# A change to a kernel

A Trainium2 kernel in raw Bass. Each change is traced through the code before it is run; then its result is given, and at the end why.

## The inputs

The reference program's inputs, by name, type and shape:

~~~text
L0_attn_x: float32 [32, 256, 128]
L0_attn_W_qkv: float32 [128, 384]
L0_attn_W_out: float32 [128, 128]
L0_ffn_router_w: float32 [8, 128]
L0_ffn_w1: float32 [128, 1536]
L0_ffn_w2: float32 [1536, 128]
~~~

## The kernel

This version passes the check below. Parts that the changes do not touch are left out, as marked.

~~~python
from contextlib import ExitStack
import numpy as np
import concourse.bass as bass
from concourse import mybir
F32 = mybir.dt.float32
F32R = mybir.dt.float32r
ALU = mybir.AluOpType
ACT = mybir.ActivationFunctionType
AX = mybir.AxisListType
B, T, D = 32, 256, 128
P = 128
RT = T // P
BG = 2
TG = BG * RT
NTOK = TG * P
NG = B // BG
NT = B * RT
HEADS, HD = 16, 8
HALF = HD // 2
WIDTHS = [128] * 4 + [256] * 4
EXP = len(WIDTHS)
WTOT = sum(WIDTHS)
# ... lines 23 to 37 stand in the diff
    def __add__(self, k):
        return Step(self.i, self.a, self.c + k, self.trips)
# ... lines 40 to 47 left out
    def value(self):
        return self.i * self.a + self.c
# ... lines 50 to 53 left out
def value(v):
    return v.value if isinstance(v, Step) else v
def due(v):
    assert (first(v) > 0) == (last(v) > 0)
    return first(v) > 0
def live(n):
    return first(n) >= 0 and last(n) < NG
def first_time(stream, n):
    return stream and not isinstance(n, Step) and n == 0
def done(n):
    if last(n) <= 0:
        return 0
    if first(n) >= NG:
        return NG
# ... lines 68 to 74 stand in the diff
    out = []
    for t in range(T_FIRST, T_LAST + 1, 2):
# ... lines 77 to 82 left out
def pipeline(eng, iteration):
    for t0, trips in runs():
        if trips == 1:
            for u in range(2):
                iteration(t0 + u, (t0 + u) % 2)
        else:
            with eng.Fori(0, trips) as i:
                for u in range(2):
                    iteration(Step(i, 2, t0 + u, trips), (t0 + u) % 2)
def constant_columns():
# ... lines 93 to 103 left out
    parts = {
# ... lines 105 to 112 left out
        "after": np.broadcast_to(EXP - 1 - np.arange(EXP)[None, :], (P, EXP)),
    }
    where, at = {}, 0
    for name, v in parts.items():
        where[name] = (at, at + v.shape[1])
# ... lines 118 to 124 stand in the diff
            return ctx.enter_context(nc.sbuf_tensor(name, shape, dt))
        def sem(name):
            return ctx.enter_context(nc.semaphore(name))
        FFN = ("f1", "f2")
        STREAMS = ("f1", "at", "f2")
        x_sb = sb("x_sb", [P, NT, D])
# ... lines 131 to 144 stand in the diff
        nx = {"f1": 2, "at": 1, "f2": 2}
        x_hi = {s: [sb(f"x_hi_{s}{u}", [P, NTOK], F32R) for u in range(nx[s])] for s in STREAMS}
        x_lo = {s: [sb(f"x_lo_{s}{u}", [P, NTOK], F32R) for u in range(nx[s])] for s in STREAMS}
# ... lines 148 to 154 left out
        ex = {s: sb(f"ex_{s}", [P, TG, EXP]) for s in FFN}
        prob = {s: sb(f"prob_{s}", [P, TG, EXP]) for s in FFN}
        geq = {s: sb(f"geq_{s}", [P, TG, EXP, EXP]) for s in FFN}
        ahead = {s: sb(f"ahead_{s}", [P, TG, EXP, EXP + 1]) for s in FFN}
        r1 = {s: sb(f"r1_{s}", [P, TG, EXP]) for s in FFN}
# ... lines 160 to 168 stand in the diff
        ka, kb = sb("ka", [P, TG, D]), sb("kb", [P, TG, D])
        ek = kb
        kf = sb("kf", [P, TG, D])
        v_sb = sb("v_sb", [P, TG, D + 1])
        kvm = sb("kvm", [P, BG, KVW])
# ... lines 174 to 180 left out
        ident = cc("ident")
# ... lines 182 to 185 left out
        same_head = cc("same_head").unsqueeze(1).to_broadcast([P, BG, D])
        in_head = cc("in_head").unsqueeze(1).to_broadcast([P, BG, HEADS])
        before = cc("before").rearrange("p (a b) -> p a b", a=EXP)
        after = cc("after")
# ... lines 190 to 203 stand in the diff
        s_bn = per("bn", STREAMS)
        s_mv = per("mv", STREAMS)
        s_ve = per("ve", STREAMS)
        s_rstd = per("rstd", STREAMS)
        s_nb = per("nb", STREAMS)
        s_xn = per("xn", STREAMS)
        s_t = per("t", STREAMS)
        s_xT = per("xT", STREAMS)
        s_hi = per("hi", STREAMS)
        s_lo = per("lo", STREAMS)
        s_logit = per("logit", FFN)
        s_ex = per("ex", FFN)
        s_rt = per("rt", FFN)
# ... lines 217 to 236 stand in the diff
        block = ctx.enter_context(nc.Block())
        @block.sync
        def _(sp):
            def load(n, u):
                if due((n - u) * 8):
                    sp.wait_ge(s_load[u], value((n - u) * 8))
# ... lines 243 to 275 stand in the diff
                pe.wait_ge(s_xn[s], value(n + 1))
                tp_free(t, pos)
# ... lines 278 to 283 stand in the diff
                pe.wait_ge(s_xT[s], value(n + 1))
                if first_time(s == "f1", n):
                    pe.wait_ge(s_router, 16)
                for k in range(TG):
                    i = mm(tp[:, k * P:(k + 1) * P], xT[s][:, k * P:(k + 1) * P], router_sb[:], start=True, stop=True)
                i.then_inc(s_logit[s], 1)
            def up(s, n, c, u, t):
                if not live(n):
                    return
                if c == 0:
                    pe.wait_ge(s_lo[s], value(n + 1))
# ... lines 295 to 339 stand in the diff
                return i
            def q_proj(n, rot, o):
                hi, lo = x_hi["at"][0][:], x_lo["at"][0][:]
                return split_product(o, [(wq_hi[:, rot, :], hi), (wq_hi[:, rot, :], lo), (wq_lo[:, rot, :], hi)])
            def q(n):
                if not live(n):
                    return
                pe.wait_ge(s_lo["at"], value(n + 1))
                if first_time(True, n):
                    pe.wait_ge(s_wa_lo, 1)
                if due(n):
                    pe.wait_ge(A["attn"], value(n))
                q_proj(n, 0, a0[:]).then_inc(A["q"], 1)
            def q_rotated(n):
                if not live(n):
                    return
                if due(n):
                    pe.wait_ge(A["atT"], value(n))
                q_proj(n, 1, a1[:]).then_inc(A["qr"], 1)
            def kv(n, b):
# ... lines 360 to 371 left out
                i.then_inc(A["kv"], 1)
            def state(n):
# ... lines 374 to 378 left out
                pe.wait_ge(A["v"], value(n * BG + BG))
# ... lines 380 to 384 left out
                i.then_inc(A["state"], 1)
            def attend(n):
# ... lines 387 to 396 left out
            def attn_transpose(n):
                if not live(n):
                    return
                pe.wait_ge(A["attn"], value(n + 1))
                for k in range(TG):
                    i = nc.tensor.transpose(a1[:, k * P:(k + 1) * P], attn[:, k, :], ident)
                i.then_inc(A["at"], 1)
            def out_proj(n):
# ... lines 405 to 409 left out
                for k in range(TG):
                    i = mm(a2[:, k * D:(k + 1) * D], attnT[:, k * P:(k + 1) * P], wout_sb[:], start=True, stop=True)
                i.then_inc(A["y"], 1)
            pe.wait_ge(s_con, 16)
# ... lines 414 to 438 stand in the diff
            fn = nc.scalar.activation
            act.dma_start(w1_raw, w1).then_inc(s_w1, 16)
# ... lines 441 to 449 stand in the diff
                act.wait_ge(s_nb[s], value(n + 1))
                if due(n):
                    act.wait_ge(s_t[s], value(n))
                for k in range(TG):
                    tile = x_sb[:, bass.ds(value(n * TG + k), 1), :].rearrange("p a d -> p (a d)")
                    i = fn(xn[s][:, k, :], tile, ACT.Identity, bias=nbias[s][:, k:k + 1], scale=rstd[s][:, k:k + 1])
                i.then_inc(s_xn[s], 1)
            def evacuate_x(s, n, t, pos):
# ... lines 458 to 464 stand in the diff
                fn(xT[s][:], tp[:], ACT.Copy).then_inc(s_xT[s], 1)
            def exp_logits(s, n):
                if not live(n):
                    return
                act.wait_ge(s_logit[s], value(n + 1))
                if due(n * RSTEPS):
# ... lines 471 to 487 stand in the diff
                    fn(eq[:], qa[:], ACT.Exp, bias=minus_one[:, 0:1]).then_inc(A["eq"], 1)
            def exp_k(n):
                if live(n):
                    act.wait_ge(A["xk"], value(n + 1))
                    fn(ek[:], ka[:], ACT.Exp, bias=minus_one[:, 0:1]).then_inc(A["ek"], 1)
            def copy_v(n):
                if not live(n):
                    return
                for b in range(BG):
                    act.wait_ge(A["kb"], value(n * BG + b + 1))
                    if b == 0:
                        if due(n):
                            act.wait_ge(A["state"], value(n))
                    src = (a2, a0)[b][:].rearrange("p (r c) -> p r c", r=RT)[:, :, D:2 * D]
                    fn(v_sb[:, b * RT:(b + 1) * RT, 0:D], src, ACT.Copy).then_inc(A["v"], 1)
            def copy_attnT(n):
                if live(n):
                    act.wait_ge(A["at"], value(n + 1))
# ... lines 506 to 534 stand in the diff
        def _(pool):
            gp = nc.gpsimd
# ... lines 537 to 542 stand in the diff
                if not live(n):
                    return
                pool.wait_ge(s_mv[s], value(n + 1))
                gp.tensor_tensor(ve[s][:], mv[s][:, :, 1], c_eps[:], ALU.add).then_inc(s_ve[s], 1)
                gp.tensor_tensor(nm[s][:], mv[s][:, :, 0], c_mone[:], ALU.mult).then_inc(s_ve[s], 1)
                pool.wait_ge(s_ve[s], value(n * 2 + 2))
                gp.tensor_tensor(rstd[s][:], ve[s][:], c_mhalf[:], ALU.pow).then_inc(s_rstd[s], 1)
                pool.wait_ge(s_rstd[s], value(n + 1))
                gp.tensor_tensor(nbias[s][:], nm[s][:], rstd[s][:], ALU.mult).then_inc(s_nb[s], 1)
            def low_part(s, n, par):
                if not live(n):
                    return
                u = par if nx[s] == 2 else 0
                pool.wait_ge(s_hi[s], value(n + 1))
                gp.tensor_tensor(x_lo[s][u][:], xT[s][:], x_hi[s][u][:].bitcast(F32), ALU.subtract).then_inc(s_lo[s], 1)
            def masked_comparison(s, n):
                if not live(n):
                    return
                pool.wait_ge(s_geq[s], value(n + 1))
# ... lines 562 to 618 stand in the diff
                h2 = D // 2
                v.tensor_copy(wq_hi[:, 0, :], wq)
                v.tensor_copy(wq_hi[:, 1, 0:h2], wq[:, h2:D])
                v.tensor_copy(wq_hi[:, 1, h2:D], wq[:, 0:h2])
                v.tensor_copy(wkv_hi[:], wkv).then_inc(s_wa_hi, 1)
                dve.wait_ge(s_wa_hi, 1)
# ... lines 625 to 627 left out
                v.tensor_tensor(wkv_lo[:], wkv, wkv_hi[:].bitcast(F32), ALU.subtract).then_inc(s_wa_lo, 1)
            def stats(s, n, par):
                if not live(n):
                    return
# ... lines 632 to 638 stand in the diff
                    dve.wait_ge(s_nb[s], value(n))
                dve.sem_inc(s_gate, 1)
                for k in range(TG):
                    tile = x_sb[:, bass.ds(value(n * TG + k), 1), :].rearrange("p a d -> p (a d)")
# ... lines 643 to 645 left out
                dve.sem_inc(s_gate, 1)
# ... lines 647 to 649 left out
            def high_part(s, n, par):
                if not live(n):
                    return
                u = par if nx[s] == 2 else 0
                dve.wait_ge(s_xT[s], value(n + 1))
                v.tensor_copy(x_hi[s][u][:], xT[s][:]).then_inc(s_hi[s], 1)
            def probabilities(s, n):
                if not live(n):
                    return
                dve.wait_ge(s_ex[s], value(n + 1))
                v.tensor_scalar(r1[s][:], ex[s][:], 1.0, None, ALU.add).then_inc(s_rt[s], 1)
# ... lines 661 to 667 left out
            def top_two(s, n):
# ... lines 669 to 676 left out
                v.tensor_tensor(r1[s][:], r1[s][:], r2[s][:], ALU.subtract).then_inc(s_rt[s], 1)
                dve.wait_ge(s_rt[s], value(n * RSTEPS + 5))
                v.scalar_tensor_tensor(chosen[s][:], r1[s][:], float(TOPK), prob[s][:], ALU.is_lt, ALU.mult) \
                    .then_inc(s_rt[s], 1)
                dve.wait_ge(s_rt[s], value(n * RSTEPS + 6))
# ... lines 682 to 713 stand in the diff
                    if due(n):
                        dve.wait_ge(A["qf"], value(n))
                    v.tensor_tensor(qa[:], a0[:].rearrange("p (b t) -> p b t", b=BG), cos_q, ALU.mult).then_inc(A["qa"], 1)
            def rope_q_sin(n):
                if not live(n):
                    return
                dve.wait_ge(A["qr"], value(n + 1))
                v.tensor_tensor(qb[:], a1[:].rearrange("p (b t) -> p b t", b=BG), sin_q, ALU.mult).then_inc(A["qb"], 1)
                dve.wait_ge(A["qb"], value(n + 1))
                v.scalar_tensor_tensor(qa[:], qa[:], 1.0, qb[:], ALU.add, ALU.add).then_inc(A["xq"], 1)
            def q_features(n):
                if live(n):
                    dve.wait_ge(A["eq"], value(n + 1))
                    if due(n):
                        dve.wait_ge(A["nd"], value(n))
                    v.scalar_tensor_tensor(qf[:].rearrange("p (b t) -> p b t", b=BG), eq[:], 1.0, qa[:], ALU.min, ALU.max) \
                        .then_inc(A["qf"], 1)
            def rope_k(n, b):
                if not live(n):
                    return
                dve.wait_ge(A["kv"], value(n * BG + b + 1))
# ... lines 735 to 738 left out
                tiles = slice(b * RT, (b + 1) * RT)
                v.tensor_tensor(ka[:, tiles, :], k, cos_k, ALU.mult).then_inc(A["ka"], 1)
                swapped = k.rearrange("p r (w c) -> p r w c", w=2)[:, :, ::-1, :]
                v.tensor_tensor(kb[:, tiles, :].rearrange("p r (w c) -> p r w c", w=2), swapped,
                                sin_k.rearrange("p r (w c) -> p r w c", w=2), ALU.mult).then_inc(A["kb"], 1)
                if b == BG - 1:
                    dve.wait_ge(A["kb"], value(n * BG + BG))
                    v.scalar_tensor_tensor(ka[:], ka[:], 1.0, kb[:], ALU.add, ALU.add).then_inc(A["xk"], 1)
            def k_features(n):
                if live(n):
                    dve.wait_ge(A["ek"], value(n + 1))
                    v.scalar_tensor_tensor(kf[:], ek[:], 1.0, ka[:], ALU.min, ALU.max).then_inc(A["kf"], 1)
            def mask_state(n):
                if not live(n):
                    return
                dve.wait_ge(A["state"], value(n + 1))
                st = a1[:].rearrange("p (b c) -> p b c", b=BG)
                v.tensor_tensor(kvm[:, :, 0:D], st[:, :, 0:D], same_head, ALU.mult).then_inc(A["kvm"], 1)
                v.tensor_tensor(kvm[:, :, D:KVW], st[:, :, D:D + 1].to_broadcast([P, BG, HEADS]), in_head, ALU.mult) \
                    .then_inc(A["kvs"], 1)
            def normalise(n):
# ... lines 760 to 776 left out
            def add_attention(n):
                if live(n):
                    dve.wait_ge(A["y"], value(n + 1))
                    tiles = x_sb[:, bass.ds(value(n * TG), TG), :]
# ... lines 781 to 825 stand in the diff
    import concourse.bacc as bacc
# ... lines 827 to 829 left out
    arrays = {
# ... lines 831 to 835 left out
        "w2": np.ascontiguousarray(L0_ffn_w2),
        "const": CONST,
    }
    nc = bacc.Bacc("TRN2", target_bir_lowering=False, num_devices=1,
# ... lines 840 to 845 stand in the diff
~~~

## The check

Each version is built for the chip and then run in the instruction-level simulator with its race detector on. The run must end, and the outputs must be finite and agree with the reference within bounds. A version can fail by a data race, a semaphore race, a deadlock, NaN or inf, wrong values, a read of memory that it has not written, or a refusal by the build. The simulator fills memory that was never written with NaN and refuses most reads of bytes that still belong to an earlier tile.

## Change 1, to the kernel above

~~~diff
--- before.py
+++ after.py
@@ -23,15 +23,13 @@
 NC = WTOT // P
 CQ = NC // TG
 TOPK = 2
-EH = EXP // 2
+TINY = 1.2e-38
 KVW = D + HEADS
 ROPE_BASE = 500000.0
 EPS = 1e-5
-SHIFT = 7
+SHIFT = 5
 T_FIRST, T_LAST = -3, NG + SHIFT - 1
-CHUNKS = []
-for w_ in WIDTHS:
-    CHUNKS.append((sum(k for _, k in CHUNKS), w_ // P))
+EXPERT = [e for e, w_ in enumerate(WIDTHS) for _ in range(w_ // P)]
 class Step:
     def __init__(self, i, a, c, trips):
         self.i, self.a, self.c, self.trips = i, a, c, trips
@@ -68,7 +66,7 @@
     assert first(n) >= 0 and last(n) <= NG
     return n
 def stages(t):
-    ns = [t + 3, t + 2, t + 1, t, t - 1, t - 2, t - 3]
+    ns = [t + 3, t + 2, t + 1, t, t - 1, t - 2]
     ns += [t + 3 - SHIFT, t + 2 - SHIFT, t + 1 - SHIFT, t - SHIFT]
     return tuple((n >= 0) + (n > 0) + (n >= NG) for n in ns)
 def runs():
@@ -118,7 +116,7 @@
         at += v.shape[1]
     return np.concatenate([np.asarray(v, np.float32) for v in parts.values()], 1), where
 CONST, WHERE = constant_columns()
-def build(nc, x_in, wqkv, wout, router, w1, w2, const, out):
+def build(nc, x_in, wqkv, wout, router, w1, w2, const, out, rows):
     ctx = ExitStack()
     with ctx:
         def sb(name, shape, dt=F32):
@@ -131,14 +129,21 @@
         con = sb("con", [P, CONST.shape[1]])
         w1_hi = sb("w1_hi", [P, WTOT], F32R)
         w1_lo = sb("w1_lo", [P, WTOT], F32R)
-        w2_sb = sb("w2_sb", [P, NC, D])
+        w2_hi = sb("w2_hi", [P, NC, D], F32R)
+        w2_lo = sb("w2_lo", [P, NC, D], F32R)
         router_sb = sb("router_sb", [P, P])
         wq_hi, wq_lo = sb("wq_hi", [P, 2, D], F32R), sb("wq_lo", [P, 2, D], F32R)
         wkv_hi, wkv_lo = sb("wkv_hi", [P, 2 * D], F32R), sb("wkv_lo", [P, 2 * D], F32R)
         wout_sb = sb("wout_sb", [P, D])
-        h_sb = {s: [sb(f"h_{s}{u}", [P, NC, NTOK]) for u in range(2)] for s in FFN}
-        early = h_sb["f2"][0][:].rearrange("p c t -> p (c t)")
-        w1_raw, wqkv_raw = early[:, 0:WTOT], early[:, WTOT:WTOT + 3 * D]
+        hid = [sb(f"hid{i}", [P, CQ, NTOK]) for i in range(2)]
+        h_hi = sb("h_hi", [P, NC, NTOK], F32R)
+        h_lo = sb("h_lo", [P, NC, NTOK], F32R)
+        g_tok = {s: sb(f"g_tok_{s}", [P, TG, EXP]) for s in FFN}
+        g_row = {s: sb(f"g_row_{s}", [EXP, NTOK]) for s in FFN}
+        g_all = {s: sb(f"g_all_{s}", [P, EXP, NTOK]) for s in FFN}
+        early = g_all["f2"][:].rearrange("p e t -> p (e t)")
+        w1_raw, w2_raw = early[:, 0:WTOT], early[:, WTOT:2 * WTOT]
+        wqkv_raw = early[:, 2 * WTOT:2 * WTOT + 3 * D]
         xn = {s: sb(f"xn_{s}", [P, TG, D]) for s in STREAMS}
         xT = sb("xT", [P, NTOK])
         xT = {s: xT for s in STREAMS}
@@ -160,9 +165,11 @@
         r2 = {s: sb(f"r2_{s}", [P, TG, EXP]) for s in FFN}
         chosen = {s: sb(f"chosen_{s}", [P, TG, EXP]) for s in FFN}
         tot = {s: sb(f"tot_{s}", [P, TG]) for s in FFN}
-        cw = {s: [sb(f"cw_{s}{u}", [P, TG, EXP]) for u in range(2)] for s in FFN}
-        prod = [sb(f"prod{i}", [P, EXP, D]) for i in range(2)]
-        t1, t2, t3 = sb("t1", [P, EXP // 2, D]), sb("t2", [P, EXP // 4, D]), sb("t3", [P, D])
+        cw = {s: sb(f"cw_{s}", [P, TG, EXP]) for s in FFN}
+        cwt = {s: sb(f"cwt_{s}", [P, TG, EXP]) for s in FFN}
+        root = {s: sb(f"root_{s}", [P, TG, EXP]) for s in FFN}
+        c_half = sb("c_half", [P, TG, EXP])
+        yT = sb("yT", [P, NTOK])
         qa, qb = sb("qa", [P, BG, T]), sb("qb", [P, BG, T])
         eq = qb
         qf = sb("qf", [P, NTOK])
@@ -190,14 +197,15 @@
         bank = [ctx.enter_context(nc.psum_tensor(f"bank{i}", [P, 512], F32)) for i in range(8)]
         tp = bank[0]
         hp = bank[1:3]
-        yp = bank[3:5]
+        yp = {"f1": bank[3], "f2": bank[4]}
         a0, a1, a2 = bank[5:8]
         s_load = [sem(f"s_load{u}") for u in range(2)]
         s_w1, s_w2, s_con, s_wqkv, s_router, s_wout = (
             sem(n) for n in ("s_w1", "s_w2", "s_con", "s_wqkv", "s_router", "s_wout"))
         s_store = sem("s_store")
         s_gate = sem("s_gate")
-        s_w1hi, s_w1lo, s_wa_hi, s_wa_lo = (sem(n) for n in ("s_w1hi", "s_w1lo", "s_wa_hi", "s_wa_lo"))
+        s_w1hi, s_w1lo, s_w2hi, s_w2lo, s_wa_hi, s_wa_lo = (
+            sem(n) for n in ("s_w1hi", "s_w1lo", "s_w2hi", "s_w2lo", "s_wa_hi", "s_wa_lo"))
         s_zero, s_pconst, s_set = sem("s_zero"), sem("s_pconst"), sem("s_set")
         def per(name, keys):
             return {s: sem(f"s_{name}_{s}") for s in keys}
@@ -217,20 +225,28 @@
         s_geq = per("geq", FFN)
         s_ahead = per("ahead", FFN)
         s_cw = per("cw", FFN)
+        s_root = per("root", FFN)
+        s_gt = per("gt", FFN)
+        s_ct = per("ct", FFN)
+        s_gr = per("gr", FFN)
+        s_gd = per("gd", FFN)
+        s_ga = per("ga", FFN)
         s_p1 = per("p1", FFN)
-        s_relu = per("relu", FFN)
+        s_z = per("z", FFN)
         s_sq = per("sq", FFN)
+        s_hhi = per("hhi", FFN)
+        s_hlo = per("hlo", FFN)
         s_p2 = per("p2", FFN)
-        s_prod = per("prod", FFN)
-        s_t1, s_t2, s_t3 = per("t1", FFN), per("t2", FFN), per("t3", FFN)
+        s_yT = per("yT", FFN)
+        s_y = per("y", FFN)
         s_x = per("x", FFN)
         names = "q qr qa qb xq eq qf kv ka kb v xk ek kf state kvm kvs nd den rden attn at atT y x2".split()
         A = {n: sem(f"s_a_{n}") for n in names}
         RSTEPS = 8
         other = {"f1": "f2", "f2": "f1"}
         off = {"f1": 0, "f2": SHIFT}
-        def through(o, s, t):
-            return done(t + (1 if s == "f2" else 0) - off[o])
+        def turns(s, t):
+            return done(t + 1 + (1 if s == "f2" else 0) - off[other[s]])
         x_dram = x_in.rearrange("b (p r) d -> p b (r d)", r=RT)
         o_dram = out.rearrange("b (p r) d -> p b (r d)", r=RT)
         x_rows = x_sb[:].rearrange("p (b r) d -> p b (r d)", r=RT)
@@ -243,33 +259,55 @@
                 g = value(n)
                 sp.dma_start(x_rows[:, bass.ds(g * BG, BG), :], x_dram[:, bass.ds(g * BG, BG), :]) \
                     .then_inc(s_load[u], 16)
-            for u in range(2):
-                load(u, u)
-            with sp.Fori(0, NG // 2 - 1) as i:
-                for u in range(2):
-                    load(Step(i, 2, 2 + u, NG // 2 - 1), u)
-            with sp.Fori(0, NG) as i:
-                n = Step(i, 1, 0, NG)
-                sp.wait_ge(s_x["f2"], value(n * TG + TG))
+            def broadcast(s, n):
+                if not live(n):
+                    return
+                sp.wait_ge(s_gr[s], value(n + 1))
+                if due(n):
+                    sp.wait_ge(s_ga[s], value(n * 16))
+                sp.dma_start(rows[s], g_row[s][:]).then_inc(s_gd[s], 16)
+                sp.wait_ge(s_gd[s], value(n * 16 + 16))
+                if due(n):
+                    sp.wait_ge(s_z[s], value(n * NC))
+                elif s == "f2":
+                    sp.wait_ge(s_w1lo, 1)
+                    sp.wait_ge(s_w2lo, 1)
+                    sp.wait_ge(s_wa_lo, 1)
+                flat = rows[s].rearrange("e t -> (e t)").unsqueeze(0).to_broadcast([P, EXP * NTOK])
+                sp.dma_start(g_all[s][:].rearrange("p e t -> p (e t)"), flat).then_inc(s_ga[s], 16)
+            def store(n):
+                if not live(n):
+                    return
+                sp.wait_ge(s_x["f2"], value(n + 1))
                 g = value(n)
                 sp.dma_start(o_dram[:, bass.ds(g * BG, BG), :], x_rows[:, bass.ds(g * BG, BG), :]) \
                     .then_inc(s_store, 16)
+            def iteration(t, par):
+                if live(t + 5):
+                    load(t + 5, 1 - par)
+                broadcast("f2", t + 1 - SHIFT)
+                store(t - SHIFT)
+                broadcast("f1", t + 2)
+            for u in range(2):
+                load(u, u)
+            pipeline(sp, iteration)
             sp.wait_ge(s_store, NG * 16)
         @block.tensor
         def _(pe):
             mm = nc.tensor.matmul
             def tp_free(t, pos):
-                n1, na, n2 = t + 2, t - 2, t + 2 - SHIFT
-                if pos > 0:
-                    n1 += 1
-                if pos > 1:
-                    na += 1
-                if due(done(n1)):
-                    pe.wait_ge(s_ex["f1"], value(done(n1)))
-                if due(done(na)):
-                    pe.wait_ge(s_xT["at"], value(done(na)))
-                if due(done(n2)):
-                    pe.wait_ge(s_ex["f2"], value(done(n2)))
+                n = [done(m + (pos > k)) for k, m in
+                     enumerate((t + 2, t + 1 - SHIFT, t - 1, t + 2 - SHIFT, t + 2))]
+                if due(n[0]):
+                    pe.wait_ge(s_ex["f1"], value(n[0]))
+                if due(n[1]):
+                    pe.wait_ge(s_gr["f2"], value(n[1]))
+                if due(n[2]):
+                    pe.wait_ge(s_xT["at"], value(n[2]))
+                if due(n[3]):
+                    pe.wait_ge(s_ex["f2"], value(n[3]))
+                if due(n[4]):
+                    pe.wait_ge(s_gr["f1"], value(n[4]))
             def transpose(s, n, t, pos):
                 if not live(n):
                     return
@@ -278,6 +316,14 @@
                 for k in range(TG):
                     i = nc.tensor.transpose(tp[:, k * P:(k + 1) * P], xn[s][:, k, :], ident)
                 i.then_inc(s_t[s], 1)
+            def weight_rows(s, n, t, pos):
+                if not live(n):
+                    return
+                pe.wait_ge(s_gt[s], value(n + 1))
+                tp_free(t, pos)
+                for k in range(TG):
+                    i = nc.tensor.transpose(tp[0:EXP, k * P:(k + 1) * P], g_tok[s][:, k, :], ident)
+                i.then_inc(s_ct[s], 1)
             def logits(s, n):
                 if not live(n):
                     return
@@ -295,45 +341,49 @@
                     if first_time(s == "f1", n):
                         pe.wait_ge(s_w1lo, 1)
                 if c < 2:
-                    m = through(other[s], s, t + 1) * NC
+                    m = turns(s, t) * NC
                     if due(m):
-                        pe.wait_ge(s_relu[other[s]], value(m))
+                        pe.wait_ge(s_z[other[s]], value(m))
                 m = n * NC + max(c - 1, 0)
                 if due(m):
-                    pe.wait_ge(s_relu[s], value(m))
+                    pe.wait_ge(s_z[s], value(m))
                 w = slice(c * P, (c + 1) * P)
                 o = hp[c % 2][:]
                 mm(o, w1_hi[:, w], x_hi[s][u][:], start=True, stop=False)
                 mm(o, w1_hi[:, w], x_lo[s][u][:], start=False, stop=False)
                 mm(o, w1_lo[:, w], x_hi[s][u][:], start=False, stop=True).then_inc(s_p1[s], 1)
-            def down(s, n, j, half, u, t):
-                if not live(n):
-                    return
-                if j == 0 and half == 0:
-                    pe.wait_ge(s_sq[s], value(n * TG + TG))
+            def down(s, n, c):
+                if not live(n):
+                    return
+                if c % CQ == 0:
+                    pe.wait_ge(s_hlo[s], value(n * TG + c // CQ + 1))
+                if c == 0:
+                    if due(n):
+                        pe.wait_ge(s_x[s], value(n))
                     if first_time(s == "f1", n):
-                        pe.wait_ge(s_w2, 16)
-                if j == 0:
-                    m = through(other[s], s, t) * (2 * TG)
-                    if due(m):
-                        pe.wait_ge(s_prod[other[s]], value(m))
-                m = n * (2 * TG) + (2 * j + half - 1)
-                if due(m):
-                    pe.wait_ge(s_prod[s], value(m))
-                for e in range(half * EH, (half + 1) * EH):
-                    c0, k = CHUNKS[e]
-                    for c in range(c0, c0 + k):
-                        i = mm(yp[half][:, (e % EH) * D:(e % EH + 1) * D], h_sb[s][u][:, c, j * P:(j + 1) * P],
-                               w2_sb[:, c, :], start=(c == c0), stop=(c == c0 + k - 1))
-                i.then_inc(s_p2[s], 1)
+                        pe.wait_ge(s_w2lo, 1)
+                o = yp[s][:]
+                mm(o, w2_hi[:, c, :], h_hi[:, c, :], start=(c == 0), stop=False)
+                mm(o, w2_hi[:, c, :], h_lo[:, c, :], start=False, stop=False)
+                i = mm(o, w2_lo[:, c, :], h_hi[:, c, :], start=False, stop=(c == NC - 1))
+                if c % CQ == CQ - 1:
+                    i.then_inc(s_p2[s], 1)
+            def back(s, n):
+                if not live(n):
+                    return
+                pe.wait_ge(s_yT[s], value(n + 1))
+                for k in range(TG):
+                    i = nc.tensor.transpose(yp[s][:, k * D:(k + 1) * D], yT[:, k * P:(k + 1) * P], ident)
+                i.then_inc(s_y[s], 1)
             def quarter(s, t, j, par):
-                n2 = t - off[s]
-                u = (par + off[s]) % 2
-                up(s, n2 + 1, CQ * j, 1 - u, t)
-                up(s, n2 + 1, CQ * j + 1, 1 - u, t)
-                down(s, n2, j, 0, u, t)
-                up(s, n2 + 1, CQ * j + 2, 1 - u, t)
-                down(s, n2, j, 1, u, t)
+                n = t + 1 - off[s]
+                u = (par + 1 + off[s]) % 2
+                d, m = (s, n) if j == TG - 1 else (other[s], turns(s, t) - 1)
+                if d != s and not live(t + (1 if s == "f2" else 0) - off[d]):
+                    m = NG
+                for k in range(CQ):
+                    up(s, n, CQ * j + k, u, t)
+                    down(d, m, CQ * ((j + 1) % TG) + k)
             def split_product(o, parts):
                 for k, (a, b) in enumerate(parts):
                     i = mm(o, a, b, start=(k == 0), stop=(k == len(parts) - 1))
@@ -414,25 +464,29 @@
             def iteration(t, par):
                 transpose("f1", t + 2, t, 0)
                 quarter("f1", t, 0, par)
-                state(t - 3)
+                state(t - 2)
                 logits("f1", t + 2)
                 quarter("f1", t, 1, par)
-                attend(t - 3)
+                weight_rows("f2", t + 1 - SHIFT, t, 1)
+                attend(t - 2)
                 quarter("f1", t, 2, par)
-                attn_transpose(t - 3)
-                transpose("at", t - 2, t, 1)
+                attn_transpose(t - 2)
+                transpose("at", t - 1, t, 2)
                 quarter("f1", t, 3, par)
-                out_proj(t - 3)
-                transpose("f2", t + 2 - SHIFT, t, 2)
+                back("f2", t - SHIFT)
+                out_proj(t - 2)
+                transpose("f2", t + 2 - SHIFT, t, 3)
                 quarter("f2", t, 0, par)
-                q(t - 2)
+                q(t - 1)
                 logits("f2", t + 2 - SHIFT)
                 quarter("f2", t, 1, par)
-                q_rotated(t - 2)
+                q_rotated(t - 1)
+                weight_rows("f1", t + 2, t, 4)
                 quarter("f2", t, 2, par)
-                kv(t - 2, 0)
-                kv(t - 2, 1)
+                kv(t - 1, 0)
+                kv(t - 1, 1)
                 quarter("f2", t, 3, par)
+                back("f1", t + 1)
             pipeline(pe, iteration)
         @block.scalar
         def _(act):
@@ -441,9 +495,12 @@
             act.dma_start(con[:], const).then_inc(s_con, 16)
             act.wait_ge(s_zero, 1)
             act.dma_start(router_sb[:, 0:EXP], router).then_inc(s_router, 16)
-            act.dma_start(w2_sb[:], w2.rearrange("(c p) d -> p c d", p=P)).then_inc(s_w2, 16)
+            act.dma_start(w2_raw.rearrange("p (c d) -> p c d", c=NC), w2.rearrange("(c p) d -> p c d", p=P)) \
+                .then_inc(s_w2, 16)
             act.dma_start(wqkv_raw, wqkv).then_inc(s_wqkv, 16)
             act.dma_start(wout_sb[:], wout).then_inc(s_wout, 16)
+            act.wait_ge(s_w1, 16)
+            fn(w1_hi[:], w1_raw, ACT.Copy).then_inc(s_w1hi, 1)
             def norm(s, n):
                 if not live(n):
                     return
@@ -458,7 +515,7 @@
                 if not live(n):
                     return
                 act.wait_ge(s_t[s], value(n + 1))
-                for q, m in (("f1", t + 2), ("at", t - 2), ("f2", t + 2 - SHIFT)):
+                for q, m in (("f1", t + 2), ("at", t - 1), ("f2", t + 2 - SHIFT)):
                     m = done(m + 1 if STREAMS.index(q) < pos else m)
                     if due(m):
                         act.wait_ge(s_lo[q], value(m))
@@ -471,17 +528,37 @@
                     act.wait_ge(s_rt[s], value(n * RSTEPS))
                 l = tp[:].rearrange("p (k e) -> p k e", k=TG)[:, :, 0:EXP]
                 fn(ex[s][:], l, ACT.Exp, scale=-1.0).then_inc(s_ex[s], 1)
-            def hidden(s, t, j, par):
-                n = t + 1 - off[s]
-                if not live(n):
-                    return
-                u = (par + 1 + off[s]) % 2
-                for c in range(CQ * j, CQ * (j + 1)):
-                    act.wait_ge(s_p1[s], value(n * NC + c + 1))
-                    fn(h_sb[s][u][:, c, :], hp[c % 2][:], ACT.Relu).then_inc(s_relu[s], 1)
-                act.wait_ge(s_relu[s], value(n * NC + CQ * (j + 1)))
-                h = h_sb[s][u][:, CQ * j:CQ * (j + 1), :]
+            def rows_of_weights(s, n):
+                if not live(n):
+                    return
+                act.wait_ge(s_ct[s], value(n + 1))
+                if due(n):
+                    act.wait_ge(s_gd[s], value(n * 16))
+                fn(g_row[s][:], tp[0:EXP, :], ACT.Copy).then_inc(s_gr[s], 1)
+            def hidden(s, n, j, t):
+                if not live(n):
+                    return
+                act.wait_ge(s_z[s], value(n * NC + CQ * (j + 1)))
+                h, c = hid[j % 2][:], slice(CQ * j, CQ * (j + 1))
                 fn(h, h, ACT.Square).then_inc(s_sq[s], 1)
+                act.wait_ge(s_sq[s], value(n * TG + j + 1))
+                m = turns(s, t) * TG + (j + 1 - TG)
+                if due(m):
+                    act.wait_ge(s_p2[other[s]], value(m))
+                m = n * TG + (j + 1 - TG)
+                if due(m):
+                    act.wait_ge(s_p2[s], value(m))
+                fn(h_hi[:, c, :], h, ACT.Copy).then_inc(s_hhi[s], 1)
+            def copy_yT(s, n, t):
+                if not live(n):
+                    return
+                act.wait_ge(s_p2[s], value(n * TG + TG))
+                if due(n):
+                    act.wait_ge(s_y[s], value(n))
+                m = done(t - SHIFT + 1) if s == "f1" else done(t + 1)
+                if due(m):
+                    act.wait_ge(s_y[other[s]], value(m))
+                fn(yT[:], yp[s][:], ACT.Copy).then_inc(s_yT[s], 1)
             def exp_q(n):
                 if live(n):
                     act.wait_ge(A["xq"], value(n + 1))
@@ -506,29 +583,37 @@
                     fn(attnT, a1[:], ACT.Copy).then_inc(A["atT"], 1)
             act.wait_ge(s_pconst, 1)
             def iteration(t, par):
+                n1, n2, n2_last = t + 1, t + 1 - SHIFT, t - SHIFT
                 evacuate_x("f1", t + 2, t, 0)
-                hidden("f1", t, 0, par)
+                hidden("f2", n2_last, 3, t - 1)
+                if first_time(True, t + 2):
+                    act.wait_ge(s_w2, 16)
+                    fn(w2_hi[:], w2_raw.rearrange("p (c d) -> p c d", c=NC), ACT.Copy).then_inc(s_w2hi, 1)
                 exp_logits("f1", t + 2)
-                norm("at", t - 2)
-                hidden("f1", t, 1, par)
+                norm("at", t - 1)
+                hidden("f1", n1, 0, t)
+                rows_of_weights("f2", n2)
                 norm("f2", t + 2 - SHIFT)
-                hidden("f1", t, 2, par)
+                hidden("f1", n1, 1, t)
                 if not live(t - SHIFT):
                     norm("f1", t + 3)
-                copy_attnT(t - 3)
-                evacuate_x("at", t - 2, t, 1)
-                hidden("f1", t, 3, par)
+                copy_attnT(t - 2)
+                evacuate_x("at", t - 1, t, 1)
+                copy_yT("f2", n2_last, t)
+                hidden("f1", n1, 2, t)
                 evacuate_x("f2", t + 2 - SHIFT, t, 2)
-                hidden("f2", t, 0, par)
+                hidden("f1", n1, 3, t)
                 exp_logits("f2", t + 2 - SHIFT)
                 if live(t - SHIFT):
                     norm("f1", t + 3)
-                hidden("f2", t, 1, par)
-                hidden("f2", t, 2, par)
-                exp_q(t - 2)
-                hidden("f2", t, 3, par)
-                copy_v(t - 2)
-                exp_k(t - 2)
+                hidden("f2", n2, 0, t)
+                rows_of_weights("f1", t + 2)
+                exp_q(t - 1)
+                hidden("f2", n2, 1, t)
+                copy_v(t - 1)
+                exp_k(t - 1)
+                copy_yT("f1", n1, t)
+                hidden("f2", n2, 2, t)
             minus_one = c_mone
             pipeline(act, iteration)
         @block.gpsimd
@@ -537,6 +622,7 @@
             gp.memset(router_sb[:], 0.0).then_inc(s_zero, 1)
             gp.memset(c_eps[:], EPS)
             gp.memset(c_mhalf[:], -0.5)
+            gp.memset(c_half[:], 0.5)
             gp.memset(c_mone[:], -1.0).then_inc(s_pconst, 1)
             pool.wait_ge(s_pconst, 1)
             def inv_std(s, n):
@@ -562,57 +648,55 @@
                 for k in range(TG):
                     i = gp.tensor_tensor(ahead[s][:, k, :, 0:EXP], geq[s][:, k, :, :], before, ALU.mult)
                 i.then_inc(s_ahead[s], 1)
-            def sum_experts(s, t, j):
-                n = t - off[s]
-                if not live(n):
-                    return
-                pool.wait_ge(s_prod[s], value(n * (2 * TG) + (2 * j + 2)))
-                p = prod[j % 2]
-                gp.tensor_tensor(t1[:], p[:, 0:4, :], p[:, 4:8, :], ALU.add).then_inc(s_t1[s], 1)
-                pool.wait_ge(s_t1[s], value(n * TG + j + 1))
-                gp.tensor_tensor(t2[:], t1[:, 0:2, :], t1[:, 2:4, :], ALU.add).then_inc(s_t2[s], 1)
-                pool.wait_ge(s_t2[s], value(n * TG + j + 1))
-                if due(n * TG + j):
-                    pool.wait_ge(s_x[s], value(n * TG + j))
-                if j == 0:
-                    m = through(other[s], s, t) * TG
-                    if due(m):
-                        pool.wait_ge(s_x[other[s]], value(m))
-                gp.tensor_tensor(t3[:], t2[:, 0, :], t2[:, 1, :], ALU.add).then_inc(s_t3[s], 1)
-                pool.wait_ge(s_t3[s], value(n * TG + j + 1))
-                tile = x_sb[:, bass.ds(value(n * TG + j), 1), :].rearrange("p a d -> p (a d)")
-                gp.tensor_tensor(tile, t3[:], tile, ALU.add).then_inc(s_x[s], 1)
+            def root_of_weights(s, n):
+                if not live(n):
+                    return
+                pool.wait_ge(s_cw[s], value(n * 3 + 3))
+                gp.tensor_tensor(root[s][:], cwt[s][:], c_half[:], ALU.pow).then_inc(s_root[s], 1)
+            def hidden_low(s, n, j):
+                if not live(n):
+                    return
+                pool.wait_ge(s_hhi[s], value(n * TG + j + 1))
+                c = slice(CQ * j, CQ * (j + 1))
+                gp.tensor_tensor(h_lo[:, c, :], hid[j % 2][:], h_hi[:, c, :].bitcast(F32), ALU.subtract) \
+                    .then_inc(s_hlo[s], 1)
             def iteration(t, par):
+                n1, n2, n2_last = t + 1, t + 1 - SHIFT, t - SHIFT
                 low_part("f1", t + 2, par)
-                sum_experts("f1", t, 0)
+                hidden_low("f2", n2_last, 3)
+                if first_time(True, t + 2):
+                    pool.wait_ge(s_w2hi, 1)
+                    gp.tensor_tensor(w2_lo[:], w2_raw.rearrange("p (c d) -> p c d", c=NC),
+                                     w2_hi[:].bitcast(F32), ALU.subtract).then_inc(s_w2lo, 1)
                 inv_std("f1", t + 3)
                 masked_comparison("f1", t + 2)
-                sum_experts("f1", t, 1)
-                sum_experts("f1", t, 2)
-                low_part("at", t - 2, 0)
-                sum_experts("f1", t, 3)
+                hidden_low("f1", n1, 0)
+                hidden_low("f1", n1, 1)
+                low_part("at", t - 1, 0)
+                root_of_weights("f1", t + 2)
+                hidden_low("f1", n1, 2)
                 low_part("f2", t + 2 - SHIFT, (par + SHIFT) % 2)
-                inv_std("at", t - 1)
-                sum_experts("f2", t, 0)
+                hidden_low("f1", n1, 3)
+                inv_std("at", t)
                 masked_comparison("f2", t + 2 - SHIFT)
-                sum_experts("f2", t, 1)
+                hidden_low("f2", n2, 0)
                 inv_std("f2", t + 3 - SHIFT)
-                sum_experts("f2", t, 2)
-                sum_experts("f2", t, 3)
+                hidden_low("f2", n2, 1)
+                root_of_weights("f2", t + 2 - SHIFT)
+                hidden_low("f2", n2, 2)
             pipeline(pool, iteration)
         @block.vector
         def _(dve):
             v = nc.vector
-            dve.wait_ge(s_w1, 16)
-            v.tensor_copy(w1_hi[:], w1_raw).then_inc(s_w1hi, 1)
-            dve.wait_ge(s_w1hi, 1)
-            v.tensor_tensor(w1_lo[:], w1_raw, w1_hi[:].bitcast(F32), ALU.subtract).then_inc(s_w1lo, 1)
             v.memset(v_sb[:, :, D:D + 1], 1.0)
             dve.wait_ge(s_con, 16)
             for s in FFN:
                 for k in range(TG):
                     i = v.tensor_copy(ahead[s][:, k, :, EXP], after)
             i.then_inc(s_set, 1)
+            def split_w1():
+                dve.wait_ge(s_w1hi, 1)
+                v.tensor_tensor(w1_lo[:], w1_raw, w1_hi[:].bitcast(F32), ALU.subtract).then_inc(s_w1lo, 1)
             def split_attention_weights():
                 dve.wait_ge(s_wqkv, 16)
                 wq, wkv = wqkv_raw[:, 0:D], wqkv_raw[:, D:3 * D]
@@ -632,7 +716,7 @@
                 if s == "f1":
                     dve.wait_ge(s_load[par], value(n * 8 + (16 - 8 * par)))
                 elif s == "at":
-                    dve.wait_ge(s_x["f1"], value(n * TG + TG))
+                    dve.wait_ge(s_x["f1"], value(n + 1))
                 else:
                     dve.wait_ge(A["x2"], value(n + 1))
                 if due(n):
@@ -682,32 +766,48 @@
                 v.reduce_sum(tot[s][:], chosen[s][:], axis=AX.X).then_inc(s_rt[s], 1)
                 dve.wait_ge(s_rt[s], value(n * RSTEPS + 7))
                 v.tensor_scalar(tot[s][:], tot[s][:], 1e-20, 2.0, ALU.add, ALU.mult).then_inc(s_rt[s], 1)
-            def expert_weights(s, n, par):
+            def expert_weights(s, n):
                 if not live(n):
                     return
                 dve.wait_ge(s_rt[s], value(n * RSTEPS + 8))
                 v.reciprocal(r2[s][:, :, 0], tot[s][:]).then_inc(s_cw[s], 1)
-                dve.wait_ge(s_cw[s], value(n * 2 + 1))
-                v.tensor_tensor(cw[s][par][:], chosen[s][:], r2[s][:, :, 0:1].to_broadcast([P, TG, EXP]), ALU.mult) \
+                dve.wait_ge(s_cw[s], value(n * 3 + 1))
+                v.tensor_tensor(cw[s][:], chosen[s][:], r2[s][:, :, 0:1].to_broadcast([P, TG, EXP]), ALU.mult) \
                     .then_inc(s_cw[s], 1)
-            def weigh(s, t, j, half, par):
-                n = t - off[s]
-                if not live(n):
-                    return
-                dve.wait_ge(s_p2[s], value(n * (2 * TG) + (2 * j + half + 1)))
-                if j == 0 and half == 0:
-                    dve.wait_ge(s_cw[s], value(n * 2 + 2))
-                if half == 0:
-                    if due(n * TG + (j - 1)):
-                        dve.wait_ge(s_t1[s], value(n * TG + (j - 1)))
+                dve.wait_ge(s_cw[s], value(n * 3 + 2))
+                v.tensor_scalar(cwt[s][:], cw[s][:], TINY, None, ALU.max).then_inc(s_cw[s], 1)
+            def masked_root(s, n):
+                if not live(n):
+                    return
+                dve.wait_ge(s_root[s], value(n + 1))
+                if due(n):
+                    dve.wait_ge(s_ct[s], value(n))
+                v.scalar_tensor_tensor(g_tok[s][:], cw[s][:], 0.0, root[s][:], ALU.is_gt, ALU.mult) \
+                    .then_inc(s_gt[s], 1)
+            def hidden(s, t, c):
+                n = t + 1 - off[s]
+                if not live(n):
+                    return
+                j = c // CQ
+                if c == 0:
+                    dve.wait_ge(s_ga[s], value(n * 16 + 16))
+                if c % CQ == 0:
+                    m = n * TG + (j - 1)
+                    if due(m):
+                        dve.wait_ge(s_hlo[s], value(m))
                     if j < 2:
-                        m = through(other[s], s, t) * TG + (j - 1)
+                        m = turns(s, t) * TG + (j - 1)
                         if due(m):
-                            dve.wait_ge(s_t1[other[s]], value(m))
-                u = (par + off[s]) % 2
-                e = slice(half * EH, (half + 1) * EH)
-                v.tensor_tensor(prod[j % 2][:, e, :], yp[half][:].rearrange("p (e d) -> p e d", e=EH),
-                                cw[s][u][:, j, e].unsqueeze(2).to_broadcast([P, EH, D]), ALU.mult).then_inc(s_prod[s], 1)
+                            dve.wait_ge(s_hlo[other[s]], value(m))
+                dve.wait_ge(s_p1[s], value(n * NC + c + 1))
+                v.scalar_tensor_tensor(hid[j % 2][:, c % CQ, :], hp[c % 2][:], 0.0, g_all[s][:, EXPERT[c], :],
+                                       ALU.max, ALU.mult).then_inc(s_z[s], 1)
+            def add_moe(s, n):
+                if live(n):
+                    dve.wait_ge(s_y[s], value(n + 1))
+                    tiles = x_sb[:, bass.ds(value(n * TG), TG), :]
+                    v.tensor_tensor(tiles, yp[s][:].rearrange("p (k d) -> p k d", k=TG), tiles, ALU.add) \
+                        .then_inc(s_x[s], 1)
             def rope_q_cos(n):
                 if live(n):
                     dve.wait_ge(A["q"], value(n + 1))
@@ -781,45 +881,59 @@
                     v.tensor_tensor(tiles, a2[:].rearrange("p (k d) -> p k d", k=TG), tiles, ALU.add).then_inc(A["x2"], 1)
             def iteration(t, par):
                 p2 = (par + SHIFT) % 2
-                if first_time(True, t):
+                if first_time(True, t + 1):
                     split_attention_weights()
-                k_features(t - 3)
+                k_features(t - 2)
                 high_part("f1", t + 2, par)
-                weigh("f1", t, 0, 0, par)
-                weigh("f1", t, 0, 1, par)
+                hidden("f1", t, 0)
+                hidden("f1", t, 1)
                 stats("f1", t + 3, (par + 1) % 2)
-                mask_state(t - 3)
+                if first_time(True, t + 3):
+                    split_w1()
+                hidden("f1", t, 2)
+                hidden("f1", t, 3)
+                mask_state(t - 2)
                 probabilities("f1", t + 2)
-                weigh("f1", t, 1, 0, par)
-                weigh("f1", t, 1, 1, par)
+                hidden("f1", t, 4)
+                hidden("f1", t, 5)
                 top_two("f1", t + 2)
-                weigh("f1", t, 2, 0, par)
-                normalise(t - 3)
-                weigh("f1", t, 2, 1, par)
-                high_part("at", t - 2, 0)
-                weigh("f1", t, 3, 0, par)
-                weigh("f1", t, 3, 1, par)
-                expert_weights("f1", t + 2, par)
-                add_attention(t - 3)
+                hidden("f1", t, 6)
+                normalise(t - 2)
+                expert_weights("f1", t + 2)
+                hidden("f1", t, 7)
+                high_part("at", t - 1, 0)
+                hidden("f1", t, 8)
+                hidden("f1", t, 9)
+                masked_root("f1", t + 2)
+                hidden("f1", t, 10)
+                hidden("f1", t, 11)
+                add_moe("f2", t - SHIFT)
+                add_attention(t - 2)
                 high_part("f2", t + 2 - SHIFT, p2)
-                stats("at", t - 1, 0)
-                weigh("f2", t, 0, 0, par)
-                weigh("f2", t, 0, 1, par)
-                rope_q_cos(t - 2)
+                hidden("f2", t, 0)
+                hidden("f2", t, 1)
+                stats("at", t, 0)
+                hidden("f2", t, 2)
+                rope_q_cos(t - 1)
+                hidden("f2", t, 3)
                 probabilities("f2", t + 2 - SHIFT)
-                weigh("f2", t, 1, 0, par)
+                hidden("f2", t, 4)
                 stats("f2", t + 3 - SHIFT, 0)
-                weigh("f2", t, 1, 1, par)
-                rope_q_sin(t - 2)
+                hidden("f2", t, 5)
                 top_two("f2", t + 2 - SHIFT)
-                weigh("f2", t, 2, 0, par)
-                weigh("f2", t, 2, 1, par)
-                rope_k(t - 2, 0)
-                rope_k(t - 2, 1)
-                weigh("f2", t, 3, 0, par)
-                q_features(t - 2)
-                weigh("f2", t, 3, 1, par)
-                expert_weights("f2", t + 2 - SHIFT, p2)
+                hidden("f2", t, 6)
+                rope_q_sin(t - 1)
+                hidden("f2", t, 7)
+                expert_weights("f2", t + 2 - SHIFT)
+                hidden("f2", t, 8)
+                rope_k(t - 1, 0)
+                hidden("f2", t, 9)
+                rope_k(t - 1, 1)
+                hidden("f2", t, 10)
+                q_features(t - 1)
+                hidden("f2", t, 11)
+                masked_root("f2", t + 2 - SHIFT)
+                add_moe("f1", t + 1)
             pipeline(dve, iteration)
 _INS = ["x", "wqkv", "wout", "router", "w1", "w2", "const"]
 def kernel(L0_attn_x, L0_attn_W_qkv, L0_attn_W_out, L0_ffn_router_w, L0_ffn_w1, L0_ffn_w2):
@@ -840,6 +954,7 @@
                    dynamic_dma_scratch_size=1024)
     aps = [nc.dram_tensor(f"in_{n}", arrays[n].shape, F32, kind="ExternalInput").ap() for n in _INS]
     out = nc.dram_tensor("out_x", (B, T, D), F32, kind="ExternalOutput").ap()
-    build(nc, *aps, out)
+    rows = {s: nc.dram_tensor(f"rows_{s}", (EXP, NTOK), F32).ap() for s in ("f1", "f2")}
+    build(nc, *aps, out, rows)
     r = run_bass_kernel_spmd(nc, [{f"in_{n}": arrays[n] for n in _INS}], core_ids=[0])
     return r.results[0]["out_x"]
~~~

### Trace

1. Hunks in order.
 - Constants: `SHIFT` goes from 7 to 5, so `T_LAST` is 16+5-1 = 20; `TINY` and `EXPERT` arrive.
 - `stages`: `t - 3` is dropped, and no `t + 5` is listed.
 - Signature: `rows` (two DRAM tensors).
 - SBUF: `w2_hi/lo`, `hid`, `h_hi/h_lo`, `g_tok`, `g_row`, `g_all`, with `early` moved into `g_all["f2"]`; `prod`, `t1`..`t3`, `h_sb` removed; `cwt`, `root`, `c_half`, `yT` added.
 - PSUM: `yp` becomes bank 3 for f1 and bank 4 for f2.
 - Semaphores: `s_w2hi/lo`, `s_root`, `s_gt`, `s_ct`, `s_gr`, `s_gd`, `s_ga`, `s_z`, `s_hhi`, `s_hlo`, `s_yT`, `s_y`; `through` becomes `turns`.
 - SP: separate load and store loops become one `pipeline(sp, iteration)` with `broadcast`.
 - PE: `tp_free` has five users of bank 0; `weight_rows`, `down`, `back` and `quarter` are new or rewritten.
 - ACT: w1 and w2 high parts, `rows_of_weights`, `hidden`, `copy_yT`.
 - Pool: `root_of_weights`, `hidden_low`, w2 low part.
 - DVE: `split_w1`, `masked_root`, `hidden`, `add_moe`; `s_x` now counts once per group.

2. Space. Removed per partition: `h_sb` 4 x 24576 = 98304 bytes, `prod` 8192, `t1`..`t3` 3584, so 110080. Added: w2 net 6144, `hid` 12288, `h_hi/h_lo` 49152, `g_all` 32768, `g_row` 4096, `yT` 2048, and about 1 KiB of small tiles, so about 107500. Usage shrinks. `early` needs 2 x 1536 + 384 = 3456 of 4096 floats and fits.

3. Does the f2 broadcast overwrite raw weights still being read? The first one meets `elif s == "f2"` and waits `s_w1lo`, `s_w2lo` and `s_wa_lo`. Each low part is produced after its high part, through `s_w1hi`, `s_w2hi`, `s_wa_hi`. The raw bytes are therefore finished with. `c_half` is set before the memset that increments `s_pconst`, for which Pool waits.

4. Is `hid` reused too soon? At j=0 of group n, `m = n*TG - 1` on `s_hlo[s]` covers the previous j=2, the last user of `hid[0]`; j=1 waits n*4, covering j=3. The other stream is covered by `turns(s, t) * TG + (j - 1)` for j below 2. For f1 at t=8, `turns` is done(4) = 4, and f2 groups 0..3 are the ones started. That closes.

5. Bank 0 has users at positions 0..4 per iteration: f1 transpose and logits, f2 weight rows, attention transpose, f2 transpose and logits, f1 weight rows. `done(m + (pos > k))` adds one for users already past this iteration. At position 4 the f2 logits count is done(t-2), matching the group just read by `exp_logits`. Ordered. In `yp`, `down` at c=0 waits `s_x[s]` at n, after `add_moe` read the bank; `back` waits `s_yT`, after ACT read it.

6. DRAM `rows`: the write waits `s_ga` at n*16, so the previous read has finished; the read waits `s_gd` at n*16+16. The Trainium skill's DMA page says that only the full completion count orders a dependent DMA, and both waits are for the full count.

7. Which x groups are loaded? `for u in range(2): load(u, u)` gives groups 0 and 1. The rest come from
 `if live(t + 5): load(t + 5, 1 - par)`.
 First trip: t=-3, parity 1, so group 2 goes to slot 0; `due(16)` waits `s_load[0]` for 16, which load 0 supplies. Slots are consistent.

8. What is `t` in the middle? `pipeline` passes an integer when a run has one trip, otherwise `Step(i, 2, t0 + u, trips)`. Run grouping rests on `stages`; the body of `runs()` is left out in part, but `stages` is the only printed phase signature. Pairs start at -3, -1, ..., 19. The listed offsets are t+3 down to t-2 and then, with SHIFT 5, t-2, t-3, t-4, t-5. All are positive from t=6 and all are below 16 up to t=12. Pair (5,6) differs because t-5 = 0 at t=5; pairs (7,8), (9,10), (11,12) have the same stages; pair (13,14) has t+3 = 16. The steady run is therefore t0=7 with 3 trips.

9. Does `live(t + 5)` hold in that run? `live` is `first(n) >= 0 and last(n) < NG`, with NG = 32/2 = 16. For u=0 the Step takes 12, 14, 16: last is 16, so false. For u=1 it takes 13, 15, 17: last is 17, so false. The test is made once in Python for the whole loop body, so no load is emitted for any trip. Groups 12, 13, 14 and 15 are skipped, although each is a valid group.

10. Does another place load them? Integer iterations t=-3..6 load groups 2..11. After the run, t=13 gives 18 and t+5 stays above 15, so nothing is loaded. The old loop `with sp.Fori(0, NG // 2 - 1)`, which covered 2..15, is removed. Slot 0 ends with groups 0, 2, 4, 6, 8, 10: six DMAs, 96. Slot 1 likewise ends at 96.

11. Who waits? `stats("f1", t + 3, ...)` waits `s_load[par]` for `n*8 + (16 - 8*par)`. In the run, t=7 is group 10: 80+16 = 96, met. t=8 is group 11 on slot 1: 88+8 = 96, met. t=9 is group 12 on slot 0: 96+16 = 112, which no increment reaches. DVE stops there. SP, PE, ACT and Pool then stop on the f1 chain. Could out-of-order issue help? No load instruction for group 12 exists, so no order can.

12. Can the hidden grouping rescue this? Only if t=7..12 were not merged into one loop, and nothing in `stages` separates t=10 from t=11, where t+5 crosses 16. Single-trip runs throughout would leave `Fori` unused.

13. Forecast: the buffer, bank and DRAM orderings checked are closed by waits, and space shrinks. The fault met on every schedule is the missing load of groups 12..15, which leaves DVE waiting for 112 on a semaphore that stays at 96. The version should stop in a hang.

Verdict before the run: it deadlocks (chance of passing: 5 in 100).

### Result

The version deadlocked.

~~~text
DeadlockException: Deadlock detected!
simulate(): machine quiescent with 20 timeline(s) still parked — deadlock:
  The program has branches, so an instruction said to be still to come may never run.
  Core 0: DVE is stuck at I-7728 (EventSemaphore, just before kernel.py:727): s_load0 (Sem100) is 96 and must be >= 112. Everything found on this core that adds to
~~~

## Why change 1 failed

Another version passed the same check. Against the failing version (the hunks that bear on the fault; 2 others are left out):

~~~diff
--- before.py
+++ after.py
@@ -278,18 +285,20 @@
             def store(n):
                 if not live(n):
                     return
-                sp.wait_ge(s_x["f2"], value(n + 1))
-                g = value(n)
+                g, final = value(n), value(n + 1)
+                sp.wait_ge(s_x["f2"], final)
+                sp.sem_inc(s_gate_sp, 1)
                 sp.dma_start(o_dram[:, bass.ds(g * BG, BG), :], x_rows[:, bass.ds(g * BG, BG), :]) \
                     .then_inc(s_store, 16)
             def iteration(t, par):
-                if live(t + 5):
-                    load(t + 5, 1 - par)
                 broadcast("f2", t + 1 - SHIFT)
                 store(t - SHIFT)
                 broadcast("f1", t + 2)
             for u in range(2):
                 load(u, u)
+            with sp.Fori(0, NG // 2 - 1) as i:
+                for u in range(2):
+                    load(Step(i, 2, 2 + u, NG // 2 - 1), u)
             pipeline(sp, iteration)
             sp.wait_ge(s_store, NG * 16)
         @block.tensor
~~~

`live` is a build-time test: `first(n) >= 0 and last(n) < NG`. Inside `eng.Fori`, `iteration` gets a `Step`, so the test decides once for every trip.

`stages` lists no `t + 5`. From t=7 to t=12 its tuple is constant, so three trips share one body. There `t + 5` is 12, 14, 16 for the first half and 13, 15, 17 for the second. Both lasts reach `NG` = 16, so `if live(t + 5)` drops the load for all trips, valid groups 12 to 15 included. Integer iterations load groups 2 to 11 only.

Slot 0 holds groups 0, 2, 4, 6, 8, 10: 6 x 16 = 96. At t=9 `stats("f1", t + 3, ...)` asks for group 12: 12*8 + 16 = 112. That matches DVE at I-7728: `s_load0` is 96 and must be >= 112.

The repair deletes `if live(t + 5)` with its load, and restores `with sp.Fori(0, NG // 2 - 1)`, whose seven trips load groups 2 to 15. That is a cure; slot 0 then reaches 128. The kernel before the change had the same loop.

The rule comes from the code, the counts also from the message. A chip would hang as well: no instruction loads group 12, and the Trainium skill's page on debugging hangs names unsatisfiable semaphore waits as a cause. Not run there.

The trace in hindsight. The forecast was right, by the real cause. Step 9 decided it, with steps 10 and 11 giving the exact 96 and 112 of the message. Recounted: `T_LAST` 20, removed space 110080 bytes, `turns` of 4 at t=8, `Step` values 12, 14, 16 and 13, 15, 17, slot totals of 96, and the waits 96, 96 and 112 all stand. Steps 8 and 12 rested on the left-out body of `runs()`; the message's 96 confirms that loads stopped after group 10 on slot 0, so the merge of t=7 to t=12 is settled. The orderings closed in steps 3 to 6 are not settled by this result, since the run stopped at group 12.

To carry over. When a guarded call moves into a software pipeline whose trips share one traced body, check that the grouping function lists the guard's offset, and evaluate the guard on the last trip: a range test on a loop variable can drop valid trips.
